# A change to a kernel

A Trainium2 kernel in raw Bass. Each change is traced through the code before it is run; then its result is given, and at the end why.

## The inputs

From the reference program:

~~~python
kernel_name = 'mk_gps_d2_gnn_r32_3c14df'
~~~

The reference program's inputs, by name, type and shape:

~~~text
x: float32 [3125, 256]
src: int32 [50000]
dst: int32 [50000]
L0_gnn_W: float32 [256, 256]
L0_gnn_att_src: float32 [256]
L0_gnn_att_dst: float32 [256]
L0_gnn_bias: float32 [256]
L0_gnn_W_ih: float32 [1024, 256]
L0_gnn_W_hh: float32 [1024, 256]
L0_mix_w_qkv: float32 [256, 768]
L0_mix_b_qkv: float32 [768]
L0_mix_kln_g: float32 [32]
L0_mix_kln_b: float32 [32]
L0_mix_vln_g: float32 [32]
L0_mix_vln_b: float32 [32]
L0_mix_w1: float32 [256, 256]
L0_mix_b1: float32 [256]
L0_mix_w2: float32 [256, 256]
L0_mix_b2: float32 [256]
L0_ffn_gate_w: float32 [256, 8]
L0_ffn_gate_b: float32 [8]
L0_ffn_W1: float32 [8, 256, 512]
L0_ffn_b1: float32 [8, 512]
L0_ffn_W2: float32 [8, 512, 256]
L0_ffn_b2: float32 [8, 256]
L1_gnn_W: float32 [256, 256]
L1_gnn_attn_l: float32 [8, 32]
L1_gnn_attn_r: float32 [8, 32]
L1_mix_Wqkv: float32 [256, 768]
L1_mix_Wproj: float32 [256, 256]
L1_mix_bproj: float32 [256]
L1_mix_ln_g: float32 [256]
L1_mix_ln_b: float32 [256]
L1_mix_Wg1: float32 [256, 64]
L1_mix_bg1: float32 [64]
L1_mix_Wg2: float32 [64, 256]
L1_mix_bg2: float32 [256]
L1_ffn_Wg: float32 [256, 8]
L1_ffn_bg: float32 [8]
L1_ffn_W1: float32 [8, 256, 512]
L1_ffn_b1: float32 [8, 512]
L1_ffn_W2: float32 [8, 512, 256]
L1_ffn_b2: float32 [8, 256]
~~~

## The kernel

This version passes the check below. Parts that the changes do not touch are left out, as marked.

~~~python
from contextlib import ExitStack
import concourse.bass as bass
from concourse import mybir
F32 = mybir.dt.float32
BF16 = mybir.dt.bfloat16
I32 = mybir.dt.int32
I16 = mybir.dt.int16
ALU = mybir.AluOpType
ACT = mybir.ActivationFunctionType
AX = mybir.AxisListType
MAX = bass.bass_isa.ReduceOp.max
N, E = 3125, 50000
P, NT = 125, 25
D = 256
KD = D // 128
HEADS, HC = 8, 32
NE, HID = 8, 512
# ... lines 18 to 25 left out
BW = 4
BLOCK = BW * 128
NBLK = -(-E // BLOCK)
STEPS = NBLK + NT - 1
TILE, BLK, SLOT, DONE = range(4)
# ... lines 31 to 33 left out
EC = E // P
class Chain:
    def __init__(self, eng, sem, per):
        self.eng, self.sem, self.per = eng, sem, per
# ... lines 38 to 50 left out
    def sem(self, name):
        self.sems.append(self.nc.alloc_semaphore(name))
        return self.sems[-1]
# ... lines 54 to 62 left out
def tile_cols(t):
    return bass.ds(t * P, P)
def valid(t):
    return not isinstance(t, int) or 0 <= t < NT
# ... lines 67 to 78 left out
def row_of(t3, t):
    return t3[:, bass.ds(t, 1), :].rearrange("p a d -> p (a d)")
def by_feature(bank):
    return bank[:, 0:KD * 128].rearrange("p (k n) -> p k n", k=KD)[:, :, 0:P]
def constants(pool, m, const_set, ident_set, ones_set):
# ... lines 84 to 97 left out
    c.link(pool.iota(m.nodes[:, :], pattern=[[1, N]], base=0, channel_multiplier=0,
# ... lines 99 to 103 left out
def load_edges(eng, m, sem):
    eng.dma_start(m.eall[:, :].rearrange("p (q x) -> p q x", x=2 * BW),
                  m.edges[0:NBLK * BLOCK, :].rearrange("(q p w) x -> p q (w x)", p=128, w=BW)).then_inc(sem, 16)
def ends_of(eng, m):
    return eng.tensor_copy(m.ends[:, :], m.eall[:, :].rearrange("p (g x) -> p g x", x=2)[:, :, 1])
def first_tables(nc, m, src, dst, x, w, jobs, jobs_in):
# ... lines 110 to 112 left out
    W = D + 2
    with Stage(nc) as c:
        def sb(n, s, d=F32):
            return c.enter_context(nc.sbuf_tensor(n, s, d))
        def sem(n):
            return c.sem(n)
        pairs = sb("edge_pairs", [P, EC, 2], I32)
        ends = sb("edge_ends", [P, 2, EC], I32)
# ... lines 121 to 159 left out
        with nc.Block() as block:
            @block.scalar
            def _(a):
# ... lines 163 to 172 left out
                for t in range(NT + 2):
                    if t < NT:
                        a.wait_ge(turned_x, t + 1)
                        a.activation(m.xT[:, :, tile_cols(t)], by_feature(m.bank[t % 2]), ACT.Copy).then_inc(staged, 1)
                    if t >= 2:
                        a.wait_ge(rowed, t - 1)
                        a.activation(m.acc[:, t - 2, 0:W], m.bank[2 + t % 2][0:P, 0:W], ACT.Copy).then_inc(row_kept, 1)
            @block.sync
            def _(sp):
                copy_rows(sp, ends[:, 1, :], dst.rearrange("(p c) -> p c", c=EC), loaded)
                copy_rows(sp, ends[:, 0, :], src.rearrange("(p c) -> p c", c=EC), loaded)
# ... lines 184 to 215 left out
            def _(v):
                k = Chain(v, chain, 0)
                v.wait_ge(loaded, 80)
                v.tensor_copy(pairs[:, :, 0], ends[:, 0, :]).then_inc(joined, 1)
                v.tensor_copy(pairs[:, :, 1], ends[:, 1, :]).then_inc(joined, 1)
                v.wait_ge(bias_set, 1)
                k.link(v.tensor_scalar(edge_of[:, :], edge_of[:, :], 0.5, None, ALU.add))
                k.link(v.tensor_copy(dstf[:, :], ends[:, 1, :]))
# ... lines 224 to 281 left out
                k.link(v.tensor_scalar(start[:, :], start[:, :], float(NBLK - 1), None, ALU.min))
# ... lines 283 to 338 left out
def order_edges(nc, m, c, unordered, pairs, dstf, first):
    def sb(n, s, d=F32):
        return c.enter_context(nc.sbuf_tensor("order_" + n, s, d))
    low = sb("low", [P, NT + 1])
    reached = sb("reached", [P, NT + 1])
    own = sb("own", [P, NT])
# ... lines 345 to 354 left out
    with nc.Block() as block:
        @block.gpsimd
        def _(pool):
            with pool.If(flags(pool) > 0):
# ... lines 359 to 361 left out
                with pool.Fori(0, EC) as i:
                    pool.wait_ge(placed, i + 1)
                    pool.sem_inc(go, 1)
                    pool.indirect_dma_start(m.edges, bass.IndirectOffsetOnAxis(ap=slot[:, 0:1], axis=0),
# ... lines 366 to 370 left out
        def _(v):
            with v.If(flags(v) > 0):
# ... lines 373 to 376 left out
                with v.Fori(0, EC) as i:
                    k.step(i)
                    k.link(v.tensor_scalar(reached[:, :], low[:, :], dstf[:, bass.ds(i, 1)], None, ALU.is_le))
                    k.link(v.tensor_tensor(own[:, :], reached[:, 0:NT], reached[:, 1:NT + 1], ALU.subtract))
# ... lines 381 to 383 left out
                    k.link(v.tensor_tensor(place[:, :], place[:, :], own[:, :], ALU.mult))
# ... lines 385 to 388 left out
                    k.link(v.tensor_copy(pair[:, :], pairs[:, bass.ds(i, 1), :].rearrange("p a x -> p (a x)")))
# ... lines 390 to 394 left out
        def _(pe):
            with pe.If(flags(pe) > 0):
                with pe.Fori(0, EC) as i:
                    pe.wait_ge(owned, i + 1)
                    pe.matmul(m.bank[2][0:P, 0:NT], m.before[:, :], own[:, :], start=True, stop=True)
                    pe.matmul(m.bank[2][:, 64:64 + NT], m.ones[0:P, :], own[:, :], start=True, stop=True).then_inc(ranked, 1)
# ... lines 401 to 416 left out
                moments(v, Chain(v, meaned, 0), m.stats, m.mean[:, :], m.var[:, :], half[:, :], other[:, :])
                root_of(v, Chain(v, rooted, 0), m.rstd[:, :], shifted[:, :], m.var[:, :], bits[:, :], half[:, :])
def weights0(nc, m, c, w):
    def sb(n, s):
        return c.enter_context(nc.sbuf_tensor(n, s, F32))
    m.nodew = sb("w0_node", [128, KD, D + 2])
    m.gatew = sb("w0_gates", [128, KD, 3 * D])
    m.gbias = sb("w0_gbias", [P, D])
    m.qkv = sb("w0_qkv", [128, KD, 3 * D])
    m.bqkv = sb("w0_bqkv", [P, 3 * D])
    m.wq = sb("w0_q", [128, KD, D])
    m.wkv = sb("w0_kv", [128, KD, 2 * D])
    m.bq = sb("w0_bq", [128, KD])
    m.bkv = sb("w0_bkv", [P, 2 * D])
    m.kgb = sb("w0_kgb", [128, 2])
    m.vgb = sb("w0_vgb", [128, 2, 128])
    m.w1 = sb("w0_w1", [128, KD, D])
    m.b1 = sb("w0_b1", [128, KD])
    m.w2 = sb("w0_w2", [128, KD, D])
    m.b2 = sb("w0_b2", [P, D])
    gn = m.gn = sb("w0_gnat", [128, 6, D])
    jobs = [(m.qkv[:, :, :], w["L0_mix_w_qkv"].rearrange("(k p) d -> p k d", p=128)),
            (m.bqkv[:, :], w["L0_mix_b_qkv"].partition_broadcast(P))]
    bqkv = w["L0_mix_b_qkv"].rearrange("(h x c) -> x h c", x=3, c=HC)
    for k in range(KD):
        for h in range(4):
            jobs.append((m.bq[h * HC:(h + 1) * HC, k:k + 1], bqkv[0, 4 * k + h, :].rearrange("(c o) -> c o", o=1)))
    for x, n in enumerate(("g", "b")):
        for h in range(4):
            jobs.append((m.kgb[h * HC:(h + 1) * HC, x:x + 1], w["L0_mix_kln_" + n].rearrange("(c o) -> c o", o=1)))
        jobs.append((m.vgb[:, x, :].rearrange("p (h c) -> p h c", c=HC),
                     w["L0_mix_vln_" + n].rearrange("(o c) -> o c", o=1).to_broadcast([4, HC]).partition_broadcast(128)))
    return jobs + [(m.w1[:, :, :], w["L0_mix_w1"].rearrange("(k p) d -> p k d", p=128)),
                   (m.w2[:, :, :], w["L0_mix_w2"].rearrange("(k p) d -> p k d", p=128)),
                   (m.b1[:, :], w["L0_mix_b1"].rearrange("(k p) -> p k", p=128)),
                   (m.b2[:, :], w["L0_mix_b2"].partition_broadcast(P)),
                   (gn[:, 0:2, :], w["L0_gnn_W_ih"][0:D, :].rearrange("(k p) d -> p k d", p=128)),
                   (gn[:, 2:4, :], w["L0_gnn_W_ih"][3 * D:4 * D, :].rearrange("(k p) d -> p k d", p=128)),
                   (gn[:, 4:6, :], w["L0_gnn_W_ih"][2 * D:3 * D, :].rearrange("(k p) d -> p k d", p=128)),
                   (m.gbias[:, :], w["L0_gnn_bias"].partition_broadcast(P))]
def edge_sums(nc, m, tag, H, side_of=None):
    R, O = 8, 5
    W = table_width(H)
    LOAD = 8
    LATE = 4
    with Stage(nc) as c:
        def sb(n, s, d=F32):
            return c.enter_context(nc.sbuf_tensor(tag + n, s, d))
        def sem(n):
            return c.sem(tag + n)
        rows = sb("_rows", [128, R, BW, W])
        one = sb("_one", [128, O, BW, P], BF16 if H == 1 else F32)
        oneT = sb("_oneT", [P, 2, BLOCK], BF16)
        parts = sb("_parts", [P, NT, 3 * 2 * H], BF16)
# ... lines 471 to 477 stand in the diff
        ident = sb("_ident", [128, 128], BF16)
        flat = msg[:, :, :, :].rearrange("p a w x -> p (a w x)") if H > 1 else None
        early = (won if H == 1 else msg)[0:P, :, :, :].rearrange("p a w x -> p (a w x)")
        rest = early[:, 0:NT * 2 * H].rearrange("p (t x) -> p t x", t=NT)
        z = sb("_z", [128, 2, BW, H])
        y = sb("_y", [128, 2, BW, H])
        gathered = [sem(f"_gathered{r}") for r in range(R)]
# ... lines 485 to 490 stand in the diff
            bounds = Bounds(nc, m, c, tag, H, [room[:, 0:2080], room[:, 2080:4128]])
            self_z, self_e = sb("_self_z", [P, NT, 1]), sb("_self_e", [P, NT, 1])
# ... lines 493 to 499 stand in the diff
        def column(eng, kind, top):
            held = {}
            def of(i):
                lo = i // LOAD * LOAD
                if i not in held:
                    n = min(LOAD, (NBLK if kind == DONE else STEPS) - lo)
                    _, regs = nc.values_load_multi_w_load_instructions(
                        m.steps[0:1, kind, lo:lo + n], engines=[eng.engine], min_val=1 if kind == DONE else 0, max_val=top,
                        skip_runtime_bounds_check_because=None if kind in (BLK, DONE) else "the step table's entries are within these bounds")
                    held.update({lo + u: r for u, r in enumerate(regs)})
                return held[i]
            return of
        with nc.Block() as block:
            @block.sync
            def _(sp):
                done = summed if H == 1 else weighed
                last_of = column(sp, DONE, STEPS)
                for q in range(NBLK):
                    last = last_of(q - LATE) if 0 <= q - LATE < NBLK - R else None
                    sp.wait_ge(gathered[q % R], (q // R + 1) * (16 * BW))
                    sp.sem_inc(landed, 1)
                    if last is not None:
                        sp.wait_ge(done, last)
                        sp.sem_inc(freed, 1)
            @block.gpsimd
            def _(pool):
                for q in range(NBLK):
                    if q == R:
                        bounds.gpsimd(pool)
                    if q >= R:
                        pool.wait_ge(freed, q - R + 1)
                    for w in range(BW):
                        at = (q * BW + w) * 2
                        pool.indirect_dma_start(rows[:, q % R, w, :], None, m.table[H],
                                                bass.IndirectOffsetOnAxis(ap=m.eall[:, at:at + 1], axis=0)).then_inc(gathered[q % R], 16)
            @block.tensor
            def _(pe):
                bounds.tensor(pe)
                slot_of = column(pe, SLOT, R - 1)
# ... lines 539 to 544 stand in the diff
                        if H == 1:
                            left, right = won[:, p % 2, w, :], rows[:, bass.ds(slot, 1), w, :].rearrange("p a x -> p (a x)")
                        else:
                            left, right = one[:, p % O, w, :], msg[:, p % 2, w, :]
                        ins = pe.matmul(sum_banks[p % 2][0:P, 0:W], left, right, start=(w == 0), stop=(w == BW - 1))
                    ins.then_inc(summed, 1)
                def scores(p):
                    pe.wait_ge(kept, p + 1)
                    if p >= 1:
                        pe.wait_ge(zchain, 4 * p - 3)
                    for w in range(BW):
                        ins = pe.matmul(scores_of[p % 2][:, w, :], oneT[:, p % 2, w * 128:(w + 1) * 128],
                                        stage[:, p % 4, :], start=True, stop=True)
# ... lines 558 to 567 stand in the diff
                for i in range(STEPS + 4):
                    if valid(i - 4):
                        sums(i - 4)
                    if valid(i - 2):
                        scores(i - 2)
                    side.tensor(pe, i)
                    if valid(i):
                        turn(i)
# ... lines 576 to 581 stand in the diff
                    a.wait_ge(self_exped, 1)
                a.wait_ge(split, 1)
                def expose(p):
                    a.wait_ge(zed, p + 1)
                    if H == 1:
                        if p >= 2:
                            a.wait_ge(weighed, p - 1)
# ... lines 589 to 596 stand in the diff
                        a.wait_ge(scored, p - 3)
                    a.activation(stage[:, p % 4, :], row_of(parts, tile), ACT.Copy)
# ... lines 599 to 605 stand in the diff
                    side.scalar(a, i)
                    if valid(i - 3):
                        expose(i - 3)
                    if valid(i):
                        keep(i)
            @block.vector
            def _(v):
                tile_of, block_of, slot_of = column(v, TILE, NT - 1), column(v, BLK, NBLK - 1), column(v, SLOT, R - 1)
                bounds.vector(v)
                if H == 1:
                    k = Chain(v, self_chain, 0)
                    k.link(v.tensor_tensor(self_z[:, :, :], m.acc[:, :, D:D + 1], m.adm[:, :, 0:1], ALU.add))
                    k.link(v.scalar_tensor_tensor(self_z[:, :, :], self_z[:, :, :], SLOPE, self_z[:, :, :], ALU.mult, ALU.max))
                    v.tensor_tensor(self_z[:, :, :], self_z[:, :, :], m.adm[:, :, 1:2], ALU.subtract).then_inc(self_zed, 1)
                whole = m.adm[:, :, 0:2 * H]
                piece = [parts[:, :, i * 2 * H:(i + 1) * 2 * H] for i in range(3)]
                k = Chain(v, split_chain, 0)
                k.link(v.tensor_copy(ident[:, :], m.ident[:, :]))
                k.link(v.tensor_copy(piece[0], whole))
                k.link(v.tensor_tensor(rest[:, :, :], whole, piece[0], ALU.subtract))
                k.link(v.tensor_copy(piece[1], rest[:, :, :]))
                k.link(v.tensor_tensor(rest[:, :, :], rest[:, :, :], piece[1], ALU.subtract))
                v.tensor_copy(piece[2], rest[:, :, :]).then_inc(split, 1)
                def rows_of(p, lo, hi):
                    return rows[:, bass.ds(slot_of(p), 1), :, lo:hi].rearrange("p a w x -> p (a w) x")
                def add(p):
                    v.wait_ge(summed, p + 1)
                    v.wait_ge(own_in, min(p + 1, NT))
                    if p > 0:
                        v.wait_ge(added, p)
                    acc = row_of(m.acc[:, :, 0:W], tile_of(p))
# ... lines 637 to 644 stand in the diff
                        if p >= 2:
                            v.wait_ge(summed, p - 1)
                        v.tensor_tensor(won[:, p % 2, :, :], one[:, p % O, :, :], wts[:, p % 2, :, :].to_broadcast([128, BW, P]),
                                        ALU.mult).then_inc(weighed, 1)
# ... lines 649 to 671 stand in the diff
                        v.wait_ge(zchain, 4 * p3 + 3)
# ... lines 673 to 678 stand in the diff
                    if valid(p3):
                        weigh(p3)
                v.wait_ge(added, STEPS)
class Logits:
    def __init__(self, nc, m, c, tag, gw):
        self.m, self.gw = m, gw
        self.gws = c.enter_context(nc.sbuf_tensor(tag + "_lgws", [128, KD, NE], F32))
        self.rowT = c.enter_context(nc.sbuf_tensor(tag + "_lrowT", [128, 2, KD, P], F32))
        self.loaded, self.turned, self.kept, self.scored = [c.sem(tag + n) for n in ("_lloaded", "_lturned", "_lkept", "_lscored")]
    def sync(self, sp):
        sp.dma_start(self.gws[:, :, :], self.gw.rearrange("(k p) e -> p k e", p=128)).then_inc(self.loaded, 16)
    def columns(self, pe):
        pe.wait_ge(self.loaded, 16)
        for k in range(KD):
            pe.matmul(self.m.bank[7][0:P, NT * NE:(NT + 1) * NE], self.m.ones[:, 0:P], self.gws[:, k, :], start=(k == 0), stop=(k == KD - 1))
    def turn(self, pe, t, added):
        pe.wait_ge(added, t + 1)
        if t >= 1:
            pe.wait_ge(self.kept, t)
        for k in range(KD):
            ins = pe.transpose(self.m.bank[6][:, k * 128:k * 128 + P], self.m.xs[:, t, k * 128:(k + 1) * 128], self.m.ident[0:P, 0:P])
        ins.then_inc(self.turned, 1)
    def keep(self, a, t):
        a.wait_ge(self.turned, t + 1)
        if t >= 2:
            a.wait_ge(self.scored, t - 1)
        a.activation(self.rowT[:, t % 2, :, :], by_feature(self.m.bank[6]), ACT.Copy).then_inc(self.kept, 1)
    def score(self, pe, t):
        pe.wait_ge(self.kept, t + 1)
        for k in range(KD):
            ins = pe.matmul(self.m.bank[7][0:P, t * NE:(t + 1) * NE], self.rowT[:, t % 2, k, :], self.gws[:, k, :], start=(k == 0), stop=(k == KD - 1))
        ins.then_inc(self.scored, 1)
def unrolled(body, lag):
    for t in range(NT + lag):
        body(t, t % 2)
def graph_attention0(nc, m, gw):
    with Stage(nc) as c:
        def sb(n, s):
            return c.enter_context(nc.sbuf_tensor("cell_" + n, s, F32))
        def sem(n):
            return c.sem("cell_" + n)
        rden = sb("rden", [P, NT])
        hb = sb("hb", [P, 2, D])
        hbT = sb("hbT", [128, 2, KD, P])
        gio = sb("gio", [P, 2, 2 * D])
        gg = sb("gg", [P, 2, D])
        cc = sb("cc", [P, 2, D])
        tc = sb("tc", [P, 2, D])
        inv, agged, tanhed, turned, kept, gated, acted = sem("inv"), sem("agged"), sem("tanhed"), sem("turned"), sem("kept"), sem("gated"), sem("acted")
        celled, ctanhed, hid, addd, based = sem("celled"), sem("ctanhed"), sem("hid"), sem("addd"), sem("based")
        logits = Logits(nc, m, c, "cell", gw)
        with nc.Block() as block:
            @block.sync
            def _(sp):
                logits.sync(sp)
            @block.vector
            def _(v):
                v.reciprocal(rden[:, :], m.acc[:, :, D + 1]).then_inc(inv, 1)
                v.wait_ge(inv, 1)
                def body(t, s):
                    if valid(t - 5):
                        v.wait_ge(ctanhed, t - 4)
                        v.tensor_tensor(cc[:, 1 - s, :], gio[:, 1 - s, D:2 * D], tc[:, 1 - s, :], ALU.mult).then_inc(hid, 1)
                    if valid(t):
# ... lines 743 to 745 left out
                        v.scalar_tensor_tensor(hb[:, s, :], row_of(m.acc[:, :, 0:D], t), rden[:, bass.ds(t, 1)], m.gbias[:, :],
                                               ALU.mult, ALU.add).then_inc(agged, 1)
                    if valid(t - 5):
# ... lines 749 to 752 left out
                    if valid(t - 6):
                        wait_count(v, addd, t - 5)
                        v.bn_stats(row_of(m.stats, t - 6), row_of(m.xs, t - 6))
                    if valid(t - 3):
# ... lines 757 to 761 left out
            def _(a):
                def body(t, s):
                    if valid(t):
                        a.wait_ge(agged, t + 1)
                        a.activation(hb[:, s, :], hb[:, s, :], ACT.Tanh).then_inc(tanhed, 1)
                    if valid(t - 3):
# ... lines 768 to 771 left out
                    if valid(t - 1):
                        a.wait_ge(turned, t)
                        wait_count(a, gated, t - 2)
                        a.activation(hbT[:, 1 - s, :, :], by_feature(m.bank[1 - s]), ACT.Copy).then_inc(kept, 1)
                    if valid(t - 4):
                        a.wait_ge(celled, t - 3)
                        a.activation(tc[:, s, :], cc[:, s, :], ACT.Tanh).then_inc(ctanhed, 1)
                    if valid(t - 7):
# ... lines 780 to 782 left out
            def _(pe):
                def body(t, s):
                    if valid(t - 1):
                        pe.wait_ge(tanhed, t)
                        wait_count(pe, kept, t - 2)
# ... lines 788 to 790 left out
                    if valid(t - 2):
                        pe.wait_ge(kept, t - 1)
# ... lines 793 to 798 left out
                    if valid(t - 7):
                        logits.turn(pe, t - 7, addd)
                    if valid(t - 8):
# ... lines 802 to 804 left out
def experts(nc, m, tag, gb, W1, b1, W2, b2, weighted, jobs, out):
# ... lines 806 to 808 left out
    with Stage(nc) as c:
        def sb(n, s, d=F32):
            return c.enter_context(nc.sbuf_tensor(tag + n, s, d))
        def sem(n):
            return c.sem(tag + n)
# ... lines 814 to 825 left out
        one = [sb(f"_one{i}", [P, NT, NE]) for i in range(2)]
        both = sb("_both", [P, NT, NE])
# ... lines 828 to 870 left out
        def halves(u, x):
            at = (u % 2 * 2 + x) * C
            return w2_rows[0:P, at:at + C, :]
# ... lines 874 to 877 left out
        masked, ranked, tabled, hot, hot_read, inverted, indexed, chosen, exped = [
# ... lines 879 to 888 left out
        def over(x, n):
            return x.unsqueeze(2).to_broadcast([P, n, NE])
# ... lines 891 to 893 left out
        with nc.Block() as block:
            @block.sync
            def _(sp):
# ... lines 897 to 906 left out
                for j in range(NB):
# ... lines 908 to 912 left out
                    sp.dma_start(w1[:, s, :, :], W1[bass.ds(e[s], 1), :, :].rearrange("a (k p) h -> p (a k) h", p=128)).then_inc(w_in[s], 16)
                    sp.dma_start(b1s[:, s, :], b1t[:, bass.ds(e[s], 1), :].rearrange("p a k -> p (a k)")).then_inc(w_in[s], 16)
# ... lines 915 to 930 left out
            def _(pool):
# ... lines 932 to 944 left out
                def gather(j):
                    if j >= SX:
                        pool.wait_ge(flipped, j - SX + 1)
                    pool.indirect_dma_start(xb[:, j % SX, :], None, m.xrows,
                                            bass.IndirectOffsetOnAxis(ap=src_i[:, j:j + 1], axis=0)).then_inc(x_in[j % SX], 16)
                def scatter(j):
                    pool.wait_ge(summed, j + 1)
                    pool.indirect_dma_start(m.yrows, bass.IndirectOffsetOnAxis(ap=dst_i[:, j:j + 1], axis=0),
# ... lines 953 to 962 left out
            def _(pe):
                pe.wait_ge(masked, 1)
                at = both[:, :, :].rearrange("p t e -> p (t e)")
                pe.matmul(rank_bank[0:P, 0:NT * NE], m.before[:, :], at, start=True, stop=True)
                pe.matmul(total_bank[:, 0:NT * NE], m.ones[0:P, :], at, start=True, stop=True).then_inc(ranked, 1)
# ... lines 968 to 995 left out
                def close(j, e):
# ... lines 997 to 1000 left out
                    for h in range(KH):
                        ins = pe.matmul(out_banks[s][:, 0:D], hT[:, s, h, :],
                                        w2[:, bass.ds(e, 1), h, :].rearrange("p a d -> p (a d)"), start=(h == 0), stop=(h == KH - 1))
# ... lines 1004 to 1016 left out
            def _(a):
# ... lines 1018 to 1020 left out
                if weighted:
                    a.wait_ge(chosen, 1)
                    a.activation(ex[:, :, :], ex[:, :, :], ACT.Exp).then_inc(exped, 1)
                    a.activation(e2[:, :], e2[:, :], ACT.Exp).then_inc(exped, 1)
# ... lines 1025 to 1034 left out
            def _(v):
# ... lines 1036 to 1040 left out
                k.link(v.tensor_tensor(lg[:, :, :], over(m.mean[:, :], NT), gsum[:, :].unsqueeze(1).to_broadcast([P, NT, NE]), ALU.mult))
# ... lines 1042 to 1044 left out
                k.link(v.tensor_tensor(lg[:, :, :], lg[:, :, :], gbs[:, :].unsqueeze(1).to_broadcast([P, NT, NE]), ALU.add))
                v.wait_ge(numbered, 7)
                src = lg[:, :, :]
                for x in range(2):
                    k.link(v.tensor_reduce(best[:, x, :], src, AX.X, ALU.max))
                    k.link(v.tensor_tensor(eq[:, :, :], src, over(best[:, x, :], NT), ALU.is_equal))
                    k.link(v.scalar_tensor_tensor(eq[:, :, :], eq[:, :, :], -100.0, ie[0:P, :].unsqueeze(1).to_broadcast([P, NT, NE]),
                                                  ALU.mult, ALU.add))
                    k.link(v.tensor_reduce(low[:, :], eq[:, :, :], AX.X, ALU.min))
                    k.link(v.tensor_tensor(one[x][:, :, :], eq[:, :, :], over(low[:, :], NT), ALU.is_equal))
                    if x == 0:
                        k.link(v.scalar_tensor_tensor(mask[:, :, :], one[0][:, :, :], -BIG, src, ALU.mult, ALU.add))
                        src = mask[:, :, :]
                v.tensor_tensor(both[:, :, :], one[0][:, :, :], one[1][:, :, :], ALU.add).then_inc(masked, 1)
# ... lines 1059 to 1068 left out
                k.link(v.tensor_tensor(past[:, :, :], bend[0:1, :].unsqueeze(1).to_broadcast([1, NB, NE]),
                                       jrow[:, :].unsqueeze(2).to_broadcast([1, NB, NE]), ALU.is_le))
# ... lines 1071 to 1076 left out
                k.link(v.tensor_tensor(incl[:, :, :], incl[:, :, :], first[:, :].unsqueeze(2).to_broadcast([128, NE, NT]), ALU.add))
                k.link(v.tensor_tensor(both[:, :, :], rank_bank[0:P, 0:NT * NE].rearrange("p (t e) -> p t e", e=NE),
                                       incl[0:P, :, :].rearrange("p e t -> p t e"), ALU.add))
                for x in range(2):
                    k.link(v.tensor_tensor(part[:, :, :], one[x][:, :, :], both[:, :, :], ALU.mult))
# ... lines 1082 to 1089 left out
                for g in range(NC // C):
                    s = g % 2
                    at = slice(g * C, (g + 1) * C)
                    if g >= 2:
                        v.wait_ge(hot_read, g - 1)
                    k.link(v.tensor_tensor(hot_hi[:, s, :, :], lane[:, 0:NB].unsqueeze(1).to_broadcast([P, C, NB]),
                                           hi[:, at].unsqueeze(2).to_broadcast([P, C, NB]), ALU.is_equal))
                    k.link(v.tensor_tensor(val[:, s, :, :], hot_hi[:, s, :, :],
                                           named[:, at].unsqueeze(2).to_broadcast([P, C, NB]), ALU.mult))
                    v.tensor_tensor(hot_lo[:, s, :, :], lane[:, :].unsqueeze(1).to_broadcast([P, C, 128]),
                                    lo[:, at].unsqueeze(2).to_broadcast([P, C, 128]), ALU.is_equal).then_inc(hot, 1)
# ... lines 1101 to 1107 left out
                if weighted:
# ... lines 1109 to 1111 left out
                    v.wait_ge(exped, 2)
# ... lines 1113 to 1121 left out
                def finish(j, e):
# ... lines 1123 to 1125 left out
                    v.tensor_tensor(y[:, j % SY, :], out_banks[j % 2][:, 0:D], b2s[:, bass.ds(e, 1), :].rearrange("p a d -> p (a d)"),
# ... lines 1127 to 1145 left out
    def sb(n, s):
        return c.enter_context(nc.sbuf_tensor(n, s, F32))
# ... lines 1148 to 1171 left out
def combine_tables1(nc, m):
    GH = D // 4
    W = D + 2 * HEADS + GH
# ... lines 1175 to 1178 left out
    with Stage(nc) as c:
        def sb(n, s, d=F32):
            return c.enter_context(nc.sbuf_tensor("ct1_" + n, s, d))
        def sem(n):
            return c.sem("ct1_" + n)
# ... lines 1184 to 1195 left out
        with nc.Block() as block:
# ... lines 1197 to 1217 left out
            def _(v):
                k = Chain(v, chain, 0)
                for b in range(KD):
                    for x in range(2):
                        k.link(v.tensor_tensor(pr[:, b, x, :], m.nodew[:, b, 0:D], m.al[:, x, :], ALU.mult))
                        at = D + x * HEADS
                        k.link(v.tensor_reduce(m.nodew[:, b, at:at + HEADS], pr[:, b, x, :].rearrange("p (h c) -> p h c", c=HC), AX.X, ALU.add))
# ... lines 1225 to 1230 left out
                def add(t, x):
                    u = t // C
                    if t % C == 0 and x == 0:
                        v.wait_ge(yy_in[u % 2], 64 * (u // 2 + 1))
                    if x == 1:
                        v.wait_ge(first, t + 1)
                    v.scalar_tensor_tensor(m.xs[:, t, :], yy[:, u % 2, x, t % C, :], m.cw[:, x, t:t + 1], m.xs[:, t, :],
                                           ALU.mult, ALU.add).then_inc(used if x else first, 1)
# ... lines 1239 to 1241 left out
                def norms(lo, hi):
                    at = slice(lo, hi)
                    v.wait_ge(counted, hi)
                    moments(v, k, m.stats[:, at, :], m.mean[:, at], m.var[:, at], half[:, at], other[:, at])
                    root_of(v, k, m.rstd[:, at], shifted[:, at], m.var[:, at], bits[:, at], half[:, at])
                    v.scalar_tensor_tensor(shift[:, at], m.mean[:, at], -1.0, m.rstd[:, at], ALU.mult, ALU.mult).then_inc(shifted_set, 1)
# ... lines 1248 to 1265 left out
                v.tensor_tensor(gates, gates, rho[:, :].unsqueeze(2).to_broadcast([P, NT, GH]), ALU.mult).then_inc(gated, 1)
            @block.scalar
            def _(a):
# ... lines 1269 to 1274 left out
                for t in range(NT + 2):
                    if t + 1 < NT and t + 1 not in ENDS:
                        norm(t + 1)
                    if t < NT:
                        a.wait_ge(turned, t + 1)
                        a.activation(m.xT[:, :, tile_cols(t)], by_feature(m.bank[t % 2]), ACT.Copy).then_inc(staged, 1)
                    if t >= 2:
                        row = m.bank[2 + t % 2]
                        a.wait_ge(rowed, t - 1)
                        a.activation(m.acc[:, t - 2, 0:D + HEADS], row[0:P, 0:D + HEADS], ACT.Copy)
                        a.activation(tail[:, t - 2, :], row[0:P, D + HEADS:W], ACT.Copy).then_inc(row_kept, 1)
# ... lines 1286 to 1292 left out
            def _(pe):
# ... lines 1294 to 1315 left out
                for g, tiles in enumerate(groups):
                    if g >= 2:
                        pe.wait_ge(bent, g - 1)
                    for t in tiles:
                        at = (t - tiles[0]) * P
                        ins = pe.transpose(m.bank[4 + g % 2][0:GH, at:at + P], tail[:, t, HEADS:], m.ident[0:P, 0:P])
# ... lines 1322 to 1324 left out
class Mix0:
# ... lines 1326 to 1328 left out
    KV = 8
    W = 129
# ... lines 1331 to 1337 left out
        def sb(n, s, d=F32):
            return c.enter_context(nc.sbuf_tensor("mix0_" + n, s, d))
# ... lines 1340 to 1353 left out
        self.after = pair[:, :, :, :].rearrange("p a k n -> p a (k n)")
# ... lines 1355 to 1372 left out
    def tensor(self, pe, i):
        m, kv, W = self.m, self.kv, self.W
        total = m.bank[5]
        if i == 0:
            pe.wait_ge(self.weights_in, self.loads)
            pe.wait_ge(self.zeroed, 1)
            pe.matmul(total[:, 0:260], self.zeros[:, 0:128], self.zeros[:, :].unsqueeze(1).to_broadcast([P, 2, 130]), start=True, stop=False)
# ... lines 1380 to 1397 left out
        if i == self.CLOSE:
            pe.matmul(total[:, 0:260], self.zeros[:, 0:128], self.zeros[:, :].unsqueeze(1).to_broadcast([P, 2, 130]),
# ... lines 1400 to 1405 left out
        if i == 2:
            pe.wait_ge(self.split, 1)
            for k in range(KD):
                for b in range(KD):
                    at = k * D + b * 128
                    ins = pe.transpose(m.bank[7][:, at:at + 128], m.wq[:, b, k * 128:(k + 1) * 128], m.ident[:, :])
# ... lines 1412 to 1459 left out
    def scalar(self, a, i):
# ... lines 1461 to 1463 left out
        if i == 1:
            for k in range(KD):
                ins = a.activation(m.wq[:, k, :].rearrange("p (h c) -> p h c", c=HC),
                                   m.qkv[:, k, :].rearrange("p (h x c) -> p h x c", x=3, c=HC)[:, :, 0, :], ACT.Copy)
# ... lines 1468 to 1473 left out
        if i == 3:
            a.wait_ge(self.qturned, 1)
            a.activation(m.wq[:, :, :].rearrange("p k n -> p (k n)"), m.bank[7][:, :], ACT.Copy).then_inc(self.qkept, 1)
        if i == self.FOLD + 1:
            a.wait_ge(self.flipped, 1)
            a.activation(self.kvT[:, :, :].rearrange("p k n -> p (k n)"), m.bank[7][:, 0:D], ACT.Copy).then_inc(self.flat, 1)
        if i == self.FOLD + 3:
            a.wait_ge(self.joined, 1)
            a.activation(self.after[:, :, :].rearrange("p k n -> p (k n)"), m.bank[4][:, :], ACT.Copy).then_inc(self.jkept, 1)
        for t in self.hide(i, 1):
            a.wait_ge(self.hidden, t + 1)
            a.activation(m.xT[:, :, tile_cols(t)], by_feature(m.bank[5]), ACT.Copy).then_inc(self.hkept, 1)
        for late, lo, hi in ((self.BENT + 1, 0, self.BENT), (NT + 1, self.BENT, NT)):
            if i == self.HIDDEN + late:
                a.wait_ge(self.hkept, hi)
                for k in range(KD):
                    at = m.xT[:, k, lo * P:hi * P]
                    ins = a.activation(at, at, ACT.Gelu, bias=m.b1[:, k:k + 1])
                ins.then_inc(self.bent, 1)
    def vector(self, v, i):
# ... lines 1494 to 1499 left out
        if i < 3:
# ... lines 1501 to 1507 left out
            for x in range(2):
                ins = v.tensor_tensor(dst[:, x * D:(x + 1) * D].rearrange("p (h c) -> p h c", c=HC), part[:, :, x, :],
                                      self.mu[0:rows, :, x].unsqueeze(2).to_broadcast([rows, HEADS, HC]), ALU.subtract)
# ... lines 1511 to 1532 left out
        for t in self.scale(i):
            b = t // self.B
            v.wait_ge(self.rooted, b + 1)
            at = kv[0:P, t % self.KV, :, 0:128].rearrange("p j (h c) -> p j h c", c=HC)
            v.tensor_tensor(at, at, self.rs[:, b % 2, t % self.B, :].rearrange("p (j h) -> p j h", j=4).unsqueeze(3).to_broadcast([P, 4, 4, HC]),
                            ALU.mult).then_inc(self.normed, 1)
        if i == self.CLOSE + 1:
            v.wait_ge(self.summed, NT + 1)
            k = self.links
            at = m.bank[5][:, 0:2 * self.W].rearrange("p (k n) -> p k n", k=KD)
            k.link(v.tensor_copy(self.sums[:, 0, :], at[:, :, 128]))
# ... lines 1544 to 1576 left out
    def mixing(self, v):
        m = self.m
        k = self.links
        gain, shift = [m.vgb[:, x, :].unsqueeze(1).to_broadcast([128, KD, 128]) for x in range(2)]
# ... lines 1581 to 1590 left out
        v.scalar_tensor_tensor(m.kv[:, :, :], self.left[:, :, :], 1.0 / N, m.headmask[:, :].unsqueeze(1).to_broadcast([128, KD, 128]),
                               ALU.mult, ALU.mult).then_inc(self.mixer, 1)
class Mix1:
# ... lines 1594 to 1600 left out
    def __init__(self, nc, m, c):
        def sb(n, s, d=F32):
            return c.enter_context(nc.sbuf_tensor("mix1_" + n, s, d))
# ... lines 1604 to 1615 left out
        names = ["zeroed", "made", "kept", "topped", "chain", "exped", "turned", "ekept", "summed", "levelled", "flipped", "flat",
                 "crossed", "mixer", "mapped", "ready", "qturned", "qkept", "queried", "bent", "gone", "out", "based", "added"]
        (self.zeroed, self.made, self.kept, self.topped, self.chain, self.exped, self.turned, self.ekept, self.summed, self.levelled,
# ... lines 1619 to 1626 left out
    def tensor(self, pe, i):
        m, total = self.m, self.m.bank[5]
        blank = self.zeros[:, :].unsqueeze(1).to_broadcast([P, 4, 128])
# ... lines 1630 to 1632 left out
        if i == 1:
            for k in range(KD):
                for b in range(KD):
                    at = k * D + b * 128
                    ins = pe.transpose(m.bank[7][:, at:at + 128], m.wqkv[:, b, k * 128:(k + 1) * 128], m.ident[:, :])
            ins.then_inc(self.qturned, 1)
        for t in self.key(i):
            if t == 1:
                pe.wait_ge(self.qkept, 1)
            if t >= 2:
                pe.wait_ge(self.kept, t - 1)
# ... lines 1644 to 1655 left out
        for t in self.context(i, 1):
            s = t % 2
            pe.wait_ge(self.exped, t + 1)
            if t == 0:
                pe.wait_ge(self.kept, NT)
# ... lines 1661 to 1667 left out
        if i == self.FOLD:
            pe.wait_ge(self.levelled, 1)
            for k in range(KD):
                for b in range(KD):
                    at = k * D + b * 128
                    ins = pe.transpose(m.bank[7][:, at:at + 128], self.sums[:, k, b * 128:(b + 1) * 128], m.ident[:, :])
# ... lines 1674 to 1682 left out
        if i == self.FOLD + 4:
            pe.wait_ge(self.mixer, 1)
            for b in range(KD):
                for k in range(KD):
                    at = b * D + k * 128
                    ins = pe.matmul(m.bank[7][:, at:at + 128], self.wqT[:, k, b * 128:(b + 1) * 128], m.kv[:, k, :], start=True, stop=True)
# ... lines 1689 to 1707 left out
    def scalar(self, a, i):
        m = self.m
        if i == 2:
            a.wait_ge(self.qturned, 1)
            a.activation(self.wqT[:, :, :].rearrange("p k n -> p (k n)"), m.bank[7][:, :], ACT.Copy).then_inc(self.qkept, 1)
        for t in self.key(i, 1):
            a.wait_ge(self.made, t + 1)
            a.activation(m.kT[:, :, tile_cols(t)], by_feature(m.bank[4 + 3 * (t % 2)]), ACT.Copy).then_inc(self.kept, 1)
        for t in self.context(i):
# ... lines 1717 to 1721 left out
            for k in range(KD):
                ins = a.activation(self.ekT[:, s, k, :], m.kT[:, k, tile_cols(t)], ACT.Exp, bias=m.nmax[:, k:k + 1],
                                   accum_out=self.part[:, k, t:t + 1])
            ins.then_inc(self.exped, 1)
        for t in self.context(i, 2):
# ... lines 1727 to 1730 left out
            a.activation(self.ek[:, s, :], m.bank[4 + 3 * s][0:P, 0:D], ACT.Copy, scale=m.rstd[:, t:t + 1]).then_inc(self.ekept, 1)
        if i == self.FOLD + 1:
            a.wait_ge(self.flipped, 1)
            a.activation(self.sumsT[:, :, :].rearrange("p k n -> p (k n)"), m.bank[7][:, :], ACT.Copy).then_inc(self.flat, 1)
        if i == self.FOLD + 5:
            a.wait_ge(self.mapped, 1)
            a.activation(m.wqkv[:, :, 0:D], m.bank[7][:, :].rearrange("p (k n) -> p k n", k=KD), ACT.Copy).then_inc(self.ready, 1)
# ... lines 1738 to 1745 left out
    def vector(self, v, i):
# ... lines 1747 to 1752 left out
        for b in due(i, self.KEYS + self.B + 1, self.B, 1, NT // self.B):
            v.wait_ge(self.kept, (b + 1) * self.B)
# ... lines 1755 to 1759 left out
        if i == self.CLOSE:
            v.wait_ge(self.exped, NT)
# ... lines 1762 to 1764 left out
        if i == self.CLOSE + 1:
# ... lines 1766 to 1769 left out
            v.tensor_tensor(self.sums[:, :, :], sums, self.level[:, :].unsqueeze(2).to_broadcast([128, KD, D]),
# ... lines 1771 to 1788 left out
def finish1(nc, m, gw):
    with Stage(nc) as c:
        def sb(n, s):
            return c.enter_context(nc.sbuf_tensor("fin1_" + n, s, F32))
        def sem(n):
            return c.sem("fin1_" + n)
        rden = sb("rden", [P, NT, HEADS])
        e = sb("e", [P, 4, D])
        chain, inverted, scaled, lowered, exped, lifted, added = [
            sem(n) for n in ("chain", "inverted", "scaled", "lowered", "exped", "lifted", "added")]
        logits = Logits(nc, m, c, "fin1", gw)
        with nc.Block() as block:
# ... lines 1801 to 1812 left out
            def _(pool):
                pool.wait_ge(inverted, 1)
                for t in range(NT):
                    o = m.acc[:, t, 0:D].rearrange("p (h c) -> p h c", c=HC)
                    pool.tensor_tensor(o, o, rden[:, t, :].unsqueeze(2).to_broadcast([P, HEADS, HC]), ALU.mult).then_inc(scaled, 1)
            @block.scalar
            def _(a):
                for t in range(NT + 4):
# ... lines 1821 to 1825 left out
                    if 1 <= t <= NT:
                        a.wait_ge(lowered, t)
                        a.activation(e[:, (t - 1) % 4, :], e[:, (t - 1) % 4, :], ACT.Exp, scale=-1.0).then_inc(exped, 1)
# ... lines 1829 to 1831 left out
            def _(v):
# ... lines 1833 to 1835 left out
                for t in range(NT + 2):
                    if t < NT:
                        v.wait_ge(exped, t + 1)
# ... lines 1839 to 1858 left out
class Bounds:
    def __init__(self, nc, m, c, tag, H, rooms):
        def sb(n, s, d=F32):
            return c.enter_context(nc.sbuf_tensor(tag + "_b" + n, s, d))
        def sem(n):
            return c.sem(tag + "_b" + n)
        def room(i, at, rows, dims):
# ... lines 1866 to 1868 left out
            got = rooms[i][0:rows, at:at + n]
            return got if len(dims) == 1 else got.rearrange("p (a b) -> p a b", b=dims[1])
        W = table_width(H)
        self.nc, self.m, self.H = nc, m, H
        self.ends = sb("_ends", [P, 2, H])
# ... lines 1874 to 1884 left out
        self.one = room(1, 0, 128, (BW, P))
# ... lines 1886 to 1895 left out
    def gpsimd(self, pool):
        m, rows, idx = self.m, self.rows, self.idx
        pool.wait_ge(self.far_set, 1)
        with pool.If(self.flag(pool) > 0):
            with pool.Fori(0, STEPS) as g:
                pool.wait_ge(self.hot, g + 1)
                pool.sem_inc(self.go, 1)
                for w in range(BW):
                    pool.indirect_dma_start(rows[:, w, :], None, m.table[self.H],
                                            bass.IndirectOffsetOnAxis(ap=idx[:, w:w + 1], axis=0)).then_inc(self.fetched, 16)
    def tensor(self, pe):
        m, H, one, wide = self.m, self.H, self.one, self.wide
        pe.wait_ge(self.ended, 1)
        pe.transpose(m.bank[4][0:2 * H, 0:P], self.ends[:, :, :].rearrange("p x h -> p (x h)"), m.ident[0:P, 0:P]).then_inc(self.crossed, 1)
# ... lines 1910 to 1912 left out
        with pe.If(self.flag(pe) > 0):
            with pe.Fori(0, STEPS) as g:
                pe.wait_ge(self.hot, g + 1)
                for w in range(BW):
                    ins = pe.transpose(m.bank[0][0:P, w * 128:(w + 1) * 128], one[:, w, :], m.ident[:, :])
# ... lines 1918 to 1923 left out
    def vector(self, v):
        nc, m, H = self.nc, self.m, self.H
        ends, all_ends, diag = self.ends, self.all_ends, self.diag
# ... lines 1927 to 1929 left out
        k.link(v.tensor_reduce(ends[:, 0, :], asrc, AX.X, ALU.max))
        k.link(v.tensor_reduce(ends[:, 1, :], asrc, AX.X, ALU.min))
        v.tensor_scalar(ends[:, 1, :], ends[:, 1, :], -1.0, None, ALU.mult).then_inc(self.ended, 1)
# ... lines 1933 to 1941 left out
        k.link(v.tensor_tensor(adm_m, adm_a, all_ends[:, 0, :].unsqueeze(1).to_broadcast([P, NT, H]), ALU.add))
        k.link(v.scalar_tensor_tensor(adm_m, adm_m, SLOPE, adm_m, ALU.mult, ALU.max))
        v.wait_ge(self.far_set, 1)
        with v.If(self.flag(v) > 0):
            self.own(v)
    def own(self, v):
        nc, m, H = self.nc, self.m, self.H
        idx, rows, one, push, wide, cand, top, best, low = (self.idx, self.rows, self.one, self.push, self.wide, self.cand, self.top,
# ... lines 1950 to 1958 left out
        with v.Fori(0, STEPS) as g:
            k.step(g)
            k.base = k.base + 1
            _, tile = nc.values_load_multi_w_load_instructions(m.steps[0:1, TILE, bass.ds(g, 1)], engines=[v.engine],
                                                               min_val=0, max_val=NT - 1)
            _, blk = nc.values_load_multi_w_load_instructions(m.steps[0:1, BLK, bass.ds(g, 1)], engines=[v.engine],
                                                              min_val=0, max_val=NBLK - 1)
            k.link(v.tensor_copy(idx[:, :], m.eall[:, bass.ds(blk[0] * (2 * BW), 2 * BW)].rearrange("p (w x) -> p w x", x=2)[:, :, 0]))
            for w in range(BW):
                k.link(v.tensor_scalar(one[:, w, :], m.nodes[:, bass.ds(tile[0] * P, P)], m.ends[:, bass.ds(blk[0] * BW + w, 1)], None, ALU.is_equal))
# ... lines 1969 to 1986 left out
def program(nc, w, out):
# ... lines 1988 to 1992 left out
    with ExitStack() as c:
        c.enter_context(nc.allow_non_contiguous_dma(reason="biases of a few hundred elements, one per partition"))
        def sb(n, s, d=F32):
            return c.enter_context(nc.sbuf_tensor(n, s, d))
        m.bank = [c.enter_context(nc.psum_tensor(f"bank{i}", [128, 512], F32)) for i in range(8)]
        m.ident = sb("ident", [128, 128])
        m.ones = sb("ones", [128, 128])
        m.before = sb("before", [P, P])
        m.headmask = sb("headmask", [128, 128])
        m.nodes = sb("nodes", [128, N], I16)
        m.ends = sb("ends", [128, NBLK * BW])
# ... lines 2004 to 2015 left out
        m.eall = sb("eall", [128, NBLK * BW * 2], I32)
# ... lines 2017 to 2054 left out
~~~

## The check

Each version is built for the chip and then run in the instruction-level simulator with its race detector on. The run must end, and the outputs must be finite and agree with the reference within bounds. A version can fail by a data race, a semaphore race, a deadlock, NaN or inf, wrong values, a read of memory that it has not written, or a refusal by the build. The simulator fills memory that was never written with NaN and refuses most reads of bytes that still belong to an earlier tile. The race detector takes semaphore waits and drains, with what follows from them, as order. Queue order serves between TensorE's matmuls and transposes, except in the row-tile case below; on another engine it does not order a compute instruction's write after an earlier compute instruction's read, whatever the distance. It also counts as data races, when nothing orders them, two engines on one PSUM bank and 32-partition quadrant, reads included; two matmuls from different row tiles of one tiling mode into one bank and quadrant; and two Pool instructions in which different Q7 cores both read or both write the same 16 partitions, the cores being counted from each operand's start partition. A wait on an engine's compute instruction covers its earlier compute instructions. Most reads of SBUF or PSUM bytes last written under another tensor's name are refused, padding included.

## Change 1, to the kernel above

~~~diff
--- before.py
+++ after.py
@@ -471,7 +471,6 @@
         stage = sb("_stage", [P, 4, 3 * 2 * H], BF16)
         near = sb("_near", [128, 2, BW, 2 * H])
         if H == 1:
-            wts = sb("_wts", [128, 2, BW, 1])
             won = sb("_won", [128, 2, BW, P])
         else:
             msg = sb("_msg", [128, 2, BW, D + H])
@@ -485,6 +484,7 @@
         landed, freed, split, split_chain, marked, turned, kept, scored, zchain, zed, exped, weighed, summed, added = [
             sem(n) for n in ("_landed", "_freed", "_split", "_split_chain", "_marked", "_turned", "_kept", "_scored", "_zchain", "_zed",
                              "_exped", "_weighed", "_summed", "_added")]
+        ends_set, laid = sem("_ends_set"), sem("_laid")
         side = side_of(c)
         if H == 1:
             room = side.kv[:, :, :, :].rearrange("p s j n -> p (s j n)")
@@ -493,7 +493,9 @@
         else:
             bounds = Bounds(nc, m, c, tag, H, [flat, one[:, :, :, :].rearrange("p o w n -> p (o w n)")])
         self_chain, self_zed, self_exped, own_in = [sem(n) for n in ("_self_chain", "_self_zed", "_self_exped", "_own_in")]
-        turn_banks, sum_banks = (m.bank[0], m.bank[6]), m.bank[2:4]
+        turn_bank, sum_banks = m.bank[0], m.bank[2:4]
+        ends = m.bank[6][:, 0:NBLK * BW]
+        wts = m.bank[6][:, NBLK * BW:NBLK * BW + 2 * BW * H].rearrange("p (s w h) -> p s w h", s=2, w=BW)
         scores_of = [m.bank[1][:, i * BW * 6 * H:(i + 1) * BW * 6 * H].rearrange("p (w x) -> p w x", w=BW) for i in (0, 1)]
         def valid(p):
             return 0 <= p < STEPS
@@ -539,6 +541,8 @@
                 def sums(p):
                     slot = slot_of(p) if H == 1 else None
                     pe.wait_ge(weighed, p + 1)
+                    if H > 1:
+                        pe.wait_ge(laid, p + 1)
                     if p >= 2:
                         pe.wait_ge(added, p - 1)
                     for w in range(BW):
@@ -558,10 +562,10 @@
                     ins.then_inc(scored, 1)
                 def turn(p):
                     pe.wait_ge(marked, p + 1)
-                    if p >= 2:
-                        pe.wait_ge(kept, p - 1)
+                    if p >= 1:
+                        pe.wait_ge(kept, p)
                     for w in range(BW):
-                        at = turn_banks[p % 2][0:P, w * 128:(w + 1) * 128]
+                        at = turn_bank[0:P, w * 128:(w + 1) * 128]
                         flags = one[:, p % O, w, :] if H == 1 else upper(one[:, p % O, w, :])
                         ins = pe.matmul(at, flags, ident[:, :], start=True, stop=True)
                     ins.then_inc(turned, 1)
@@ -576,6 +580,7 @@
             @block.scalar
             def _(a):
                 tile_of = column(a, TILE, NT - 1)
+                a.activation(ends, m.ends[:, :], ACT.Copy).then_inc(ends_set, 1)
                 if H == 1:
                     a.wait_ge(self_zed, 1)
                     a.activation(self_e[:, :, :], self_z[:, :, :], ACT.Exp).then_inc(self_exped, 1)
@@ -589,8 +594,11 @@
                         a.activation(wts[:, p % 2, :, :], z[:, p % 2, :, :], ACT.Exp).then_inc(exped, 1)
                     else:
                         if p >= 2:
+                            a.wait_ge(weighed, p - 1)
+                        a.activation(wts[:, p % 2, :, :], z[:, p % 2, :, :], ACT.Exp).then_inc(exped, 1)
+                        if p >= 2:
                             a.wait_ge(summed, p - 1)
-                        a.activation(msg[:, p % 2, :, D:D + H], z[:, p % 2, :, :], ACT.Exp).then_inc(exped, 1)
+                        a.activation(msg[:, p % 2, :, D:D + H], z[:, p % 2, :, :], ACT.Exp).then_inc(laid, 1)
                 def keep(p):
                     tile = tile_of(p)
                     if p >= 4:
@@ -599,7 +607,7 @@
                     a.wait_ge(turned, p + 1)
                     if p >= 2:
                         a.wait_ge(scored, p - 1)
-                    a.activation(oneT[:, p % 2, :], turn_banks[p % 2][0:P, :], ACT.Copy).then_inc(kept, 1)
+                    a.activation(oneT[:, p % 2, :], turn_bank[0:P, :], ACT.Copy).then_inc(kept, 1)
                 for i in range(STEPS + 4):
                     if H == 1 and i < NT:
                         a.activation(m.acc[:, i, 0:W], m.acc[:, i, 0:W], ACT.Copy, scale=self_e[:, i, 0:1]).then_inc(own_in, 1)
@@ -637,8 +645,10 @@
                     v.tensor_tensor(acc, acc, sum_banks[p % 2][0:P, 0:W], ALU.add).then_inc(added, 1)
                 def mark(p):
                     nodes = m.nodes[:, bass.ds(tile_of(p) * P, P)].unsqueeze(1).to_broadcast([128, BW, P])
-                    ends = m.ends[:, bass.ds(block_of(p) * BW, BW)].unsqueeze(2).to_broadcast([128, BW, P])
-                    v.tensor_tensor(one[:, p % O, :, :], nodes, ends, ALU.is_equal).then_inc(marked, 1)
+                    if p == 0:
+                        v.wait_ge(ends_set, 1)
+                    own = ends[:, bass.ds(block_of(p) * BW, BW)].unsqueeze(2).to_broadcast([128, BW, P])
+                    v.tensor_tensor(one[:, p % O, :, :], nodes, own, ALU.is_equal).then_inc(marked, 1)
                 def weigh(p):
                     v.wait_ge(exped, p + 1)
                     if H == 1:
@@ -649,23 +659,23 @@
                     else:
                         v.tensor_tensor(msg[:, p % 2, :, 0:D].rearrange("p w (h x) -> p w h x", h=H),
                                         rows_of(p, 0, D).rearrange("p w (h x) -> p w h x", h=H),
-                                        msg[:, p % 2, :, D:D + H].unsqueeze(3).to_broadcast([128, BW, H, D // H]),
+                                        wts[:, p % 2, :, :].unsqueeze(3).to_broadcast([128, BW, H, D // H]),
                                         ALU.mult).then_inc(weighed, 1)
                 for i in range(STEPS + 5):
                     p, p3, p5 = i, i - 3, i - 5
                     zq, yq = z[:, p3 % 2, :, :], y[:, p3 % 2, :, :]
-                    if valid(p5):
-                        add(p5)
-                    if valid(p):
-                        mark(p)
                     if valid(p3):
                         v.wait_ge(scored, p3 + 1)
                         v.tensor_reduce(near[:, p3 % 2, :, :], scores_of[p3 % 2].rearrange("p w (c x) -> p w x c", c=3),
                                         AX.X, ALU.add).then_inc(zchain, 1)
+                    if valid(p5):
+                        add(p5)
                     if valid(p3):
                         here = rows_of(p3, D, D + H)
                         v.wait_ge(landed, block_of(p3) + 1)
                         v.wait_ge(zchain, 4 * p3 + 1)
+                        if H > 1 and p3 >= 2:
+                            v.wait_ge(laid, p3 - 1)
                         v.tensor_tensor(zq, here, near[:, p3 % 2, :, 0:H], ALU.add).then_inc(zchain, 1)
                         v.wait_ge(zchain, 4 * p3 + 2)
                         v.scalar_tensor_tensor(yq, zq, SLOPE, zq, ALU.mult, ALU.max).then_inc(zchain, 1)
@@ -673,6 +683,8 @@
                         v.tensor_tensor(zq, yq, near[:, p3 % 2, :, H:2 * H], ALU.subtract).then_inc(zchain, 1)
                         v.wait_ge(zchain, 4 * p3 + 4)
                         v.tensor_scalar(zq, zq, 0.0, None, ALU.min).then_inc(zed, 1)
+                    if valid(p):
+                        mark(p)
                     if H > 1 and i < NT:
                         v.memset(m.acc[:, i, 0:W], 0.0).then_inc(own_in, 1)
                     side.vector(v, i)
~~~

### Trace

1. The diff, hunk by hunk.
- 471: SBUF tensor `_wts` goes.
- 485: semaphores `ends_set` and `laid` arrive.
- 493: bank 0 becomes the only turn bank; bank 6 holds `ends` and `wts`.
- 539: for H > 1, `sums` waits on `laid`.
- 558: `turn` waits `kept >= p` and writes bank 0 only.
- 576: ScalarE copies `m.ends` into bank 6.
- 589: for H > 1, `expose` writes `wts`, then `msg[..., D:D+H]`.
- 599: `keep` reads bank 0.
- 637: `mark` reads `ends` from bank 6 after `ends_set`.
- 649: H > 1 `weigh` reads `wts`; the vector loop is reordered to reduce, `add`, z chain; a `laid` wait is added.
- 673: `mark` now stands after the instruction that increments `zed`.

2. Shapes in bank 6. `NBLK = -(-50000 // 512)` = 98, so `ends` covers columns 0 to 391. `wts` has 2*4*H columns: 8 for H = 1 (392 to 399), 64 for H = 8 (392 to 455). Both fit the 512 fp32 columns of one 2 KiB bank. All 128 partitions are used, hence all four quadrants. The dtype is F32, so ScalarE may write it, and each VectorE instruction takes one PSUM tensor input (`own` in `mark`, `wts` in `weigh`). The operands are legal.

3. First writes. `ends` is written by `a.activation(ends, m.ends[:, :], ACT.Copy).then_inc(ends_set, 1)`, and `mark(0)` waits `ends_set >= 1`; later marks follow on VectorE behind that wait. `wts` slot p % 2 is written by `expose(p)` and read after `exped >= p + 1`. Both stand under the bank's own name. No unwritten read arises.

4. The single turn bank. `turn(1)` waits `kept >= 1`, incremented by `keep(0)` after its read of bank 0. `keep(1)` waits `turned >= 2`. At p = 50 the pair is `kept >= 50` and `turned >= 51`. TensorE writes and ScalarE reads of bank 0 alternate strictly, and this closes.

5. Could the tighter `kept` wait or the reordering hang? In TensorE trip i, `turn(i)` needs `keep(i - 1)` from ScalarE trip i - 1 and `mark(i)` from VectorE trip i. VectorE trip i first needs `scored >= i - 2`, from `scores(i - 3)` in TensorE trip i - 1, and `summed >= i - 4`, from `sums(i - 5)` in the same trip. `sums(i - 5)` needs `weigh(i - 5)`, from VectorE trip i - 2. For H > 1, `laid` for p comes in ScalarE trip p + 3 and `sums(p)` runs in TensorE trip p + 4. The z chain of p3 waits `laid >= p3 - 1`, from two trips earlier. Every dependency reaches backward, at the last trips as well; no cycle appears.

6. Slots of `one`. `mark(p)` overwrites slot p % 5. For p = 5, `add(0)` comes earlier in the same VectorE trip and waits `summed >= 1`, which covers the TensorE reads in `sums(0)` and `turn(0)`, and through `weighed` the H = 1 read in `weigh(0)`. Closed by `v.wait_ge(summed, p + 1)`.

7. The z buffer for H > 1. `expose` reads z twice, and the second read ends in `laid`. The z write of p3 = 2 waits `laid >= 1`, which covers both reads of `expose(0)`. For H = 1 the only read is the `wts` Exp, and `weigh(p3 - 2)` waited on its `exped` earlier on VectorE. The reuse is ordered.

8. Who touches bank 6 at the same time? ScalarE writes it in `a.activation(wts[:, p % 2, :, :], ...)`; VectorE reads it in `mark` and `weigh`. The Trainium skill's PSUM page states that two engines on one bank and quadrant at once collide even on disjoint columns, ScalarE and VectorE included. Each `wts` write must therefore be ordered against every `mark`, not just against readers of its own columns.

9. H = 1, trip i = 3. VectorE runs the z chain of p3 = 0; its last instruction is `v.tensor_scalar(zq, zq, 0.0, None, ALU.min).then_inc(zed, 1)`, which brings `zed` to 1. Next on VectorE is `mark(3)`, reading `ends`. ScalarE in trip 3 reaches `expose(0)`, whose wait is `zed >= 1`; with p < 2 there is no `weighed` wait. Its Exp then writes columns 392 to 395 of bank 6. `zed` = 1 covers marks 0 to 2, which precede the increment, but not `mark(3)`.

10. Does anything else put `mark(3)` before that Exp? `marked` is consumed only by `turn`; `turn(3)` waits `marked >= 4`, and its result reaches ScalarE in `keep(3)`, which follows `expose(0)` in trip 3. The previous `keep(2)` shows only `marked >= 3`. `side.scalar(a, 3)` waits `qturned`, from TensorE's side trip 2, which precedes `turn(2)`; some side lines are left out. In the other direction, does `mark(3)` wait for the Exp? VectorE waits `exped >= 1` only in `weigh(0)`, after `mark(3)`. No printed line orders the two.

11. A middle trip, i = 50: `expose(47)` waits `zed >= 48` and `weighed >= 46`, both met before `mark(50)`. Again `mark(50)` and the Exp for 47 are free of each other. For H = 8 the same pair exists with 32 columns written per Exp. In the last five trips no `mark` is issued, so the pair vanishes there.

12. The other pairing, `weigh(p - 1)` against Exp p, closes: `zed >= p + 1` comes from an instruction after `weigh(p - 1)` on VectorE and covers it. Only `mark(p + 3)` is left exposed.

13. Weighing. Shapes, first writes, slot reuse and progress all hold. The fault met first is the unordered ScalarE write and VectorE read of bank 6, from trip 3 of the first edge pass and on nearly every later trip. The machine would issue both on the same `zed` edge, so the forecast is a PSUM bank conflict reported as a data race.

Verdict before the run: it fails with a data race (chance of passing: 4 in 100).

### Result

The version failed with a data race.

~~~text
PsumBankConflict: PSUM bank conflict (core 0): Activation WRITE(bank6) and the earlier DVE READ(bank6) both use PSUM bank 6, partitions 0-31, and nothing orders them: the earlier instruction is DVE instruction #187 and engine Activation is only synchronized with DVE instructions through #186.
Prior Instruction I-12054 : DVE TensorTensor out=[dt.bfloat16@es0_one_set+1500:[[2500, 128], [1, 500]]] in=[dt.int16@nodes_set:R[DVE_tmp_12059][[3125, 128], [0, 4], [1, 125]], dt.float32@bank6_set:R[DVE_tmp_12065][[512, 128], [1, 4], [0, 125]]] op=AluOpType.is_equal  update:S[es0_marked]++1
Current Instruction I-9586 : ACT Activation wait:S[es0_zed]>=1 out=[dt.float32@bank6_set+392:[[512, 128], [1, 4]]] in=[dt.float32@es0_z_set:[[8, 128], [1, 4]], 0, 1, 0] func=ActivationFunctionType.Exp  update:S[es0_exped]++1
~~~

## Trying a fix

Step 9 found this fault: DVE #187 is `mark(3)` reading `ends`. The Exp writing `bank6_set+392` is `expose(0)`, whose `es0_zed` >= 1 covers DVE only through #186, the `zed` increment. `expose(p)` must also wait for `mark(p + 3)`; `exped` in `weigh(p)` already orders later marks, so the new instruction order stays.

~~~diff
--- before.py
+++ after.py
@@ -589,4 +589,5 @@
                 def expose(p):
                     a.wait_ge(zed, p + 1)
+                    a.wait_ge(marked, min(p + 4, STEPS))
                     if H == 1:
                         if p >= 2:
~~~

`marked >= p + 4` puts `mark(p + 3)` before Exp p, and `mark(p + 4)` follows `weigh(p)`, which waits for that Exp. The minimum with `STEPS` = 122 serves the last exposures. `mark(p + 3)` stands before `weigh(p)` and needs only earlier trips, so no cycle forms. For H = 8, `add(p - 2)` still protects the `msg` slot before `weigh(p)`. The left-out lines of `Bounds` and the sides may still hide a use of bank 6; that is the main risk. Chance of passing: 86 in 100.

The patched version passed the check.

The run confirms that the patched version passes; it was not run on a chip. The patch cures the fault: `mark(p + 3)` now precedes Exp p for both values of H. It gives up the overlap of that pair, which the bank rule forbids, and keeps every part of the change. Issuing `mark(p)` between `add(p5)` and the z chain would let `zed` cover it too. The pass also bears out that the left-out lines hide no conflict on bank 6 that this run reaches.

## Why change 1 failed

The deciding rule, stated by the check and by the Trainium skill's PSUM page, is that two engines on one bank and quadrant conflict even on disjoint columns, reads included, when nothing orders their accesses. The passing kernel read `m.ends` and `_wts` in SBUF, and its `mark` stood before the z chain.

A chip would be harmed if the accesses overlap: the PSUM page reports `PSUM_COLLISION` and mostly wrong data in the colliding read, while a write that collided only with a read landed intact (not run here).

The trace in hindsight. The forecast was right. Steps 8 to 10 decided it: the bank rule, then the missing order in trip 3. The result confirms that nothing orders the pair in the first pass; step 10 had left some side lines open. The H = 8 conflict in step 11 was not reached in the failing run. The pass of the patched version supports steps 2 to 7 in the simulator; step 6's closure through `add(0)` still applies, since the patch leaves the VectorE order alone.

To carry over. When operands move from SBUF into one shared PSUM bank, check that every access there by one engine is ordered against every access by another engine to that bank and quadrant, reads included and whatever the columns. Where an access is moved past a semaphore increment, check which waits no longer cover it.
